# Switching to the three-way weight scheme one image earlier, with the preparation of its weight forms and sums rescheduled into heads 2 to 5

A Trainium2 kernel in Tile, reviewed for correctness before it was run.

## The reference

~~~python
import numpy as np
import jax
import jax.numpy as jnp
def _softmax(x, axis=-1):
    return jax.nn.softmax(x, axis=axis)
def _gelu(x):
    return jax.nn.gelu(x, approximate=True)
def _silu(x):
    return jax.nn.silu(x)
def _sigmoid(x):
    return jax.nn.sigmoid(x)
def _layernorm(x, axis=-1, eps=1e-5):
    m = jnp.mean(x, axis=axis, keepdims=True)
    v = jnp.var(x, axis=axis, keepdims=True)
    return (x - m) / jnp.sqrt(v + eps)
def _scatter_add(tgt, idx, src, axis=0):
    return tgt.at[idx].add(src)
def _segment_sum(src, seg, n):
    return jax.ops.segment_sum(src, seg, n)
kernel_name = 'mk_conv_seq_d1_conv_nchw512_10f044'
def setup_inputs(seed: int = 0):
    np.random.seed(seed)
    _w = jnp.asarray
    def _rec_inputs():
        import jax
        import jax.numpy as jnp
        _gk = jax.random.key(seed)
        x = 7.22e-05 + 1 * jax.random.normal(jax.random.fold_in(_gk, 1), (16, 512, 32, 32), jnp.float32)
        return x
    x = _rec_inputs()
    def _L0_conv_setup():
        import jax, jax.numpy as jnp
        import numpy as np
        NUM_HEADS = 4
        NUM_GROUPS = 8
        EPS = 1e-05
        key = jax.random.key(seed)
        ks = jax.random.split(key, 4)
        b, c, h, w = (16, 512, 32, 32)
        x = jax.random.normal(ks[0], (b, c, h, w), dtype=jnp.float32)
        norm_gamma = jnp.ones((c,), dtype=jnp.float32)
        norm_beta = jnp.zeros((c,), dtype=jnp.float32)
        qkv_w = jax.random.normal(ks[1], (3 * c, c), dtype=jnp.float32) * c ** (-0.5)
        qkv_b = jnp.zeros((3 * c,), dtype=jnp.float32)
        proj_w = jax.random.normal(ks[2], (c, c), dtype=jnp.float32) * c ** (-0.5)
        proj_b = jnp.zeros((c,), dtype=jnp.float32)
        return {'x': x, 'norm_gamma': norm_gamma, 'norm_beta': norm_beta, 'qkv_w': qkv_w, 'qkv_b': qkv_b, 'proj_w': proj_w, 'proj_b': proj_b}
    _L0_conv_all = _L0_conv_setup()
    _L0_conv_in = {k: v for k, v in _L0_conv_all.items() if k in ('norm_gamma', 'norm_beta', 'qkv_w', 'qkv_b', 'proj_w', 'proj_b', )}
    del _L0_conv_all
    return {
        "x": x,
        "L0_conv_norm_gamma": _L0_conv_in["norm_gamma"],
        "L0_conv_norm_beta": _L0_conv_in["norm_beta"],
        "L0_conv_qkv_w": _L0_conv_in["qkv_w"],
        "L0_conv_qkv_b": _L0_conv_in["qkv_b"],
        "L0_conv_proj_w": _L0_conv_in["proj_w"],
        "L0_conv_proj_b": _L0_conv_in["proj_b"],
    }
def reference(x, L0_conv_norm_gamma, L0_conv_norm_beta, L0_conv_qkv_w, L0_conv_qkv_b, L0_conv_proj_w, L0_conv_proj_b):
    import jax
    import jax.numpy as jnp
    def _L0_conv_ref(x, norm_gamma, norm_beta, qkv_w, qkv_b, proj_w, proj_b):
        import jax, jax.numpy as jnp
        import numpy as np
        NUM_HEADS = 4
        NUM_GROUPS = 8
        EPS = 1e-05
        b, c, h, w = x.shape
        nh = NUM_HEADS
        dh = c // nh
        n = h * w
        xg = x.reshape(b, NUM_GROUPS, -1)
        mu = jnp.mean(xg, axis=-1, keepdims=True)
        var = jnp.var(xg, axis=-1, keepdims=True)
        xn = ((xg - mu) * jax.lax.rsqrt(var + EPS)).reshape(b, c, h, w)
        xn = xn * norm_gamma[:, None, None] + norm_beta[:, None, None]
        qkv = jnp.einsum('oc,bchw->bohw', qkv_w, xn) + qkv_b[:, None, None]
        q, k, v = jnp.split(qkv, 3, axis=1)
        def to_heads(t):
            return t.reshape(b, nh, dh, n).transpose(0, 1, 3, 2)
        q, k, v = (to_heads(q), to_heads(k), to_heads(v))
        scale = dh ** (-0.5)
        attn = jax.nn.softmax(jnp.einsum('bhnd,bhmd->bhnm', q, k) * scale, axis=-1)
        out = jnp.einsum('bhnm,bhmd->bhnd', attn, v)
        out = out.transpose(0, 1, 3, 2).reshape(b, c, h, w)
        out = jnp.einsum('oc,bchw->bohw', proj_w, out) + proj_b[:, None, None]
        return x + out
    def _gn(v, G=32, eps=1e-5):
        B_, C_, H_, W_ = v.shape
        g = v.reshape(B_, G, C_ // G, H_, W_)
        m = jnp.mean(g, axis=(2, 3, 4), keepdims=True)
        s = jnp.var(g, axis=(2, 3, 4), keepdims=True)
        return ((g - m) / jnp.sqrt(s + eps)).reshape(v.shape)
    def _ln_c(v, eps=1e-6):
        m = jnp.mean(v, axis=1, keepdims=True)
        s = jnp.var(v, axis=1, keepdims=True)
        return (v - m) / jnp.sqrt(s + eps)
    def _ln_t(v, eps=1e-5):
        m = jnp.mean(v, axis=-1, keepdims=True)
        s = jnp.var(v, axis=-1, keepdims=True)
        return (v - m) / jnp.sqrt(s + eps)
    def _to_tokens(v):
        B_, C_, H_, W_ = v.shape
        return v.reshape(B_, C_, H_ * W_).transpose(0, 2, 1)
    def _from_tokens(t, like):
        B_, C_, H_, W_ = like.shape
        return t.transpose(0, 2, 1).reshape(B_, C_, H_, W_)
    x = _L0_conv_ref(x, L0_conv_norm_gamma, L0_conv_norm_beta, L0_conv_qkv_w, L0_conv_qkv_b, L0_conv_proj_w, L0_conv_proj_b)
    return x
~~~

## The kernel before

This version passed the check below.

Parts that the change does not touch are left out, as marked.

~~~python
import math
from contextlib import ExitStack, nullcontext
import concourse.bass as bass
import concourse.tile as tile
from concourse import mybir
from concourse.bass import ds, ts
from concourse.masks import make_identity
from concourse._compat import with_exitstack
F32 = mybir.dt.float32
I32 = mybir.dt.int32
AF = mybir.ActivationFunctionType
ALU = mybir.AluOpType
AX = mybir.AxisListType
P = 128
HEADS = 4
GROUPS = 8
EPS = 1e-5
BLK = 32
HALF = 512
LIMIT = 1e20
URGENT = 40
class Norm:
# ... lines 23 to 27 left out
    def chunk(self, mv, x, c):
        for step in self.chunk_steps(mv, x, c):
            step()
    def chunk_steps(self, mv, x, c):
        nc = self.nc
        st = self.gn.tile([P, self.n // HALF, 6], F32, tag="st", name="st")
# ... lines 34 to 38 left out
    def group(self, mv, first=0):
        for step in self.group_steps(mv, first):
            step()
        return self.result
    def group_steps(self, mv, first=0, sign=1.0):
        nc, gn, k = self.nc, self.gn, mv.shape[1]
        t = {}
        def tile_(n):
            t[n] = gn.tile([P, k], F32, tag=n, name=n)
            return t[n]
        def bank(n):
            tag = self.tags[n == "pv"]
            t[n] = self.ps.tile([P, HALF], F32, tag=tag, name=n)[:, :k]
# ... lines 52 to 69 left out
    def shift(self, mu, sc, first=0):
        nc, k = self.nc, mu.shape[1]
        t = self.gn.tile([P, k], F32, tag="t", name="t")
        self.pin(nc.vector.tensor_mul(t, mu, sc))
        sh = self.gn.tile([P, k], F32, tag="sh", name="sh")
# ... lines 75 to 96 left out
):
    nc = tc.nc
    B, C, N = x.shape
    NCC = C // P
    NH2 = N // HALF
    NB = N // P
    GC = C // GROUPS
    SCALE = 1.0 / math.sqrt(C // HEADS)
    assert C // HEADS == P and P % GC == 0 and GC % 32 == 0 and NCC == 4 and NH2 == 2
    dims = (B, C, N, NCC, NH2, NB, GC, SCALE)
    const = ctx.enter_context(tc.tile_pool(name="const", bufs=1))
    avg = const.tile([P, P], F32, name="avg")
    neghalf = const.tile([P, NCC], F32, name="neghalf")
    gamma_sb = const.tile([P, NCC], F32, name="gamma_sb")
    beta_sb = const.tile([P, NCC], F32, name="beta_sb")
    qkb_sb = const.tile([P, 2 * NCC], F32, name="qkb_sb")
    vb_sb = const.tile([P, NCC], F32, name="vb_sb")
    projb_sb = const.tile([P, NCC], F32, name="projb_sb")
    flag = const.tile([1, 1], I32, name="flag")
# ... lines 116 to 124 left out
FACTORS = {
# ... lines 126 to 128 left out
SLOTS = {
# ... lines 130 to 132 left out
PARTS = (4, 3)
KC = 2
Q = 256
OUTER = ((1, 5), (2, 6), (7, 4), (3,))
ORDER = (1, 2, 6, 5, 7, 4, 3)
THIRDS = ((7, 8), (5, 2), (3, 4), (0, 1), (11, 6), (13, 10), (9,), (14, 12))
W3 = 342
S3 = (0, 341, 682)
H3 = W3 // 2
RAW_B = {7: (0, 2), 8: (1, 0), 10: (1, 1), 13: (0, 1)}
RAW_A = {3: (1, 0), 4: (2, 1), 5: (2, 0), 9: (0, 1)}
FORMS_B = {
    1: ((5, "+", (0, 0), (0, 2)), (2, "+", (0, 2), (1, 0))),
    2: ((3, "-", (0, 0), (1, 0)), (4, "+", (1, 0), (1, 2))),
    3: ((0, "-", (1, 1), (1, 2)), (1, "-", 3, (0, 1))),
    4: ((11, "+", (0, 2), 0), (6, "-", (0, 2), (1, 2))),
    6: ((9, "+", 1, (1, 1)),),
    7: ((14, "-", (0, 0), (0, 1)), (12, "-", (0, 1), 11)),
}
FORMS_A = (
    (8, "+", (1, 0), (1, 1)), (2, "-", 8, (2, 1)), (7, "-", 2, (2, 0)),
    (13, "+", (0, 0), (1, 0)), (11, "-", 13, 7), (10, "+", (0, 1), (1, 1)),
    (0, "+", 10, 11), (6, "-", (2, 1), (1, 1)), (12, "+", (0, 0), (2, 0)),
    (14, "+", (0, 0), (0, 1)), (1, "-", (1, 0), (0, 1)),
)
PLACES = (
    (0, (0, 2)), (1, (0, 1)), (2, (0, 1)), (1, (0, 2)), (0, (1, 2)), (2, (0, 2)),
    (1, (1,)), (1, (0, 2)),
)
BIASED = {0: "-q-v", 2: "v", 3: "v", 5: "k+v", 12: "k-v", 14: "q+v"}
BIASED_PROJ = {2: 0, 3: 0, 7: 1}
HOMES = "ABABABCABABABACB"
OLD = 3
EARLY = (0, 1, 2, 3, 4, 10)
BUILD_A = (
    (3, "o", (0,), True), (4, "v", (1,), False), (6, "o", (0,), False), (7, None, (0,), True),
)
BUILD_B = (
    ((5, None, (0, 5, 10)),),
    ((8, "v", (2, 9)), (9, None, (0,))),
)
FOLLOWS = {
    5: (8,), 7: (9,), 8: (10,), 9: (11,), 10: (12,), 11: (13,), 12: (14, 15),
}
FIRST_UNITS = (
    1, 0, 1, 1, 1, 2, 1, 2, 2, 1, 1, 2, 3, 2, 3, 3, 2, 2, 3, 4, 3, 4, 4, 3, 3, 4, 4, 4, 4,
)
def fast_path(ctx, tc, x, sources, out, consts, flag, dims):
    nc = tc.nc
    B, C, N, NCC, NH2, NB, GC, SCALE = dims
    gamma, beta, qkv_wT, qk_b, v_b, proj_wT, proj_b = sources
    avg, neghalf, gamma_sb, beta_sb, qkb_sb, vb_sb, projb_sb = consts
    HC = C // 2
    PAIRS = HEADS // 2
    DRAM, PSUM = bass.MemoryType.DRAM, bass.MemoryType.PSUM
    one = ctx.enter_context(tc.tile_pool(name="one", bufs=1))
    wpool = ctx.enter_context(tc.tile_pool(name="w", bufs=2))
    xpool = ctx.enter_context(tc.tile_pool(name="x", bufs=1))
    tpool = ctx.enter_context(tc.tile_pool(name="t", bufs=1))
    rpool = ctx.enter_context(tc.tile_pool(name="r", bufs=1))
    qkpool = ctx.enter_context(tc.tile_pool(name="qk", bufs=PAIRS))
    vpool = ctx.enter_context(tc.tile_pool(name="v", bufs=3))
    opool = ctx.enter_context(tc.tile_pool(name="o", bufs=HEADS + 2))
    ppool = ctx.enter_context(tc.tile_pool(name="p", bufs=3))
    lpool = ctx.enter_context(tc.tile_pool(name="l", bufs=1))
    upool = ctx.enter_context(tc.tile_pool(name="u", bufs=2))
    ypool = ctx.enter_context(tc.tile_pool(name="y", bufs=2))
    gn = ctx.enter_context(tc.tile_pool(name="gn", bufs=2))
    dpool = ctx.enter_context(tc.tile_pool(name="rows", bufs=4, space=DRAM))
    kept = ctx.enter_context(tc.tile_pool(name="kept", bufs=1, space=DRAM))
    ps_s = ctx.enter_context(tc.tile_pool(name="ps_s", bufs=2, space=PSUM))
    ps_o = ctx.enter_context(tc.tile_pool(name="ps_o", bufs=1, space=PSUM))
    ps_a = ctx.enter_context(tc.tile_pool(name="ps_a", bufs=2, space=PSUM))
    opening_banks = ExitStack()
    banks = {"first": opening_banks.enter_context(
        tc.tile_pool(name="ps_y", bufs=2, space=PSUM)
    )}
    def other_banks():
        opening_banks.close()
        banks["own"] = ctx.enter_context(tc.tile_pool(name="ps_z", bufs=1, space=PSUM))
    spans = one.tile([BLK, B * HEADS], F32, name="spans")
    ones = one.tile([BLK, 1], F32, name="ones")
    table = one.tile([P, 2, BLK], F32, name="table")
    xs, xb, vs, qs, ks, os_, ob = {}, {}, {}, {}, {}, {}, {}
    mvs, scaled, xw, qw = {}, {}, {}, {}
    old = min(OLD, B)
    every_x = xpool.tile([P, NCC * N], F32, tag="x", name="x")
    def load_x(b, chunks=range(NCC)):
        for c in chunks:
            if b not in xw:
                xw[b] = every_x
# ... lines 224 to 230 left out
    home = {
        h: tpool.tile([P, 4, HALF], F32, tag=f"home{h}", name=f"home_{h}") for h in "AB"
    }
    load_x(0)
    primer = one.tile([BLK, 1], F32, name="primer")
# ... lines 236 to 245 left out
    def stats_steps(b, c):
        mean, spread_ = table[:, 0, c : c + 1], table[:, 1, c : c + 1]
        t = {}
        def first():
            if b == 1 and c < KC:
                if c == 0:
                    beside["junk"] = opool.tile([P, N], F32, tag="o", name="junk_1")
                t["junk"] = beside["junk"]
            else:
                t["junk"] = lpool.tile(
# ... lines 256 to 258 left out
            sums = t["sums"] = gn.tile([P, 3], F32, tag="st", name=f"sums_{b}_{c}")
# ... lines 260 to 270 left out
    def stats_group(b):
# ... lines 272 to 275 left out
        def gather():
            t["all"] = lpool.tile([P, N], F32, tag="tt", name=f"groups_{b}")
# ... lines 278 to 287 left out
        def scale():
            back = t["all"][:, 8 * BLK : 10 * BLK].rearrange("p (s j) -> p s j", s=2)
            v.transpose(back, t["both"].unsqueeze(2).to_broadcast([P, 2, BLK]))
            sc = gn.tile([P, NCC], F32, tag="sc", name="sc")
            v.tensor_mul(sc, back[:, 1, k], gamma_sb)
            sh = norm.shift(back[:, 0, k], sc)
            for c in range(NCC):
                scaled[b, c] = sc, sh, c
        def part(n, step):
            with tc.issue_after(added[b - 1, 1, n].ins), tc.high_priority(2 * URGENT):
                step()
        first, second = (2, 3) if b == 1 else (3, 4) if b <= old else (2, 2)
        return [lambda: part(first, gather), lambda: part(second, scale)]
# ... lines 301 to 304 left out
    def own_t4(name="ot4"):
        t = tpool.tile([P, KC, HALF], F32, tag="ot4", name=name)
        return t
    def halves(tiles, prefix):
# ... lines 309 to 313 left out
        for n in ("t2", "t3", "t4"):
            if prefix == "x":
                t = tpool.tile([P, KC, HALF], F32, tag="f", bufs=3, name=f"x{n}")
# ... lines 317 to 321 left out
        return b
    def sums_of_b(b, rows=(1, 2, 3), chunks=range(KC)):
        def sub(o, i, j):
            for k in chunks:
                latest["difference"] = nc.vector.tensor_sub(b[o][k], b[i][k], b[j][k])
        if 1 in rows:
# ... lines 328 to 358 left out
    for site in (*range(PAIRS), "proj", "v"):
        for g, group in enumerate(OUTER):
            for t, m in enumerate(PARTS):
                store[site, g, t] = kept.tile(
                    [P, len(group), m, P], F32, name=f"kept_{site}_{g}_{t}"
                )
    def stage_blocks(site):
# ... lines 366 to 368 left out
        for i in range(3):
            t = opool.tile([P, N], F32, tag="o", name=f"st_{site}_{i}")
# ... lines 371 to 378 left out
    def group_weights(site, g, first):
# ... lines 380 to 382 left out
        w = [
            (lpool if own else wpool).tile(
# ... lines 385 to 446 left out
    def stage_v():
        beside["v"] = vpool.tile([P, 4, HALF], F32, tag="v", name="wv")
        for i, n in enumerate(("a11", "s1", "a12", "s2")):
            wv[n] = beside["v"][:, i].rearrange("p (k m) -> p k m", m=HC)
        two = [ypool.tile([P, KC, HALF], F32, tag="y", name=f"wv_{i}") for i in range(2)]
# ... lines 452 to 462 left out
    def keep_kept(site, part, eng):
        if site == "v":
            t = rpool.tile([P, 4, HALF], F32, tag=f"r{part}", name=f"kv_tt_{part}")
            tt = t[:, :2].rearrange("p s (f d) -> p s f d", d=P)
            beside["s4"] = t[:, 2].rearrange("p (f d) -> p f d", d=P)
        else:
            tt = lpool.tile([P, 2, 4, P], F32, tag="tt", name=f"kproj_tt_{part}")
# ... lines 470 to 497 left out
    def strassen(name, mm, out_, width=HALF, upper_first=False, copy=None, seeded=False):
        t = {}
        def bank(which):
# ... lines 501 to 506 left out
            return pool.tile([P, HALF], F32, tag=which, bufs=bufs, name=f"{name}_{which}")
        def kept_copy(n):
            t[n] = upool.tile(
# ... lines 510 to 528 left out
        def p2():
            if seeded:
                mm(t["z"], 2, False)
                out_("c11", t["z"])
                return
            own = upper_first
            acc = ps_s.tile([P, HALF], F32, tag="s", name=f"{name}_z") if own else bank("z")
            mm(acc, 2, True)
            out_("c11", acc, t["p1"])
        def p6():
            mm(t["x"], 6, False)
            kept_copy("u2")
        def p5():
            t["y"] = bank("y")
            mm(t["y"], 5, True)
        def p7():
            mm(t["x"], 7, False)
            kept_copy("u3")
            out_("c22", t["y"], t["u3"])
        def p4():
            mm(t["x"], 4, False)
            out_("c21", t["x"])
        def p3():
            mm(t["y"], 3, False)
            out_("c12", t["y"], t["u2"])
        units = {1: p1, 2: p2, 3: p3, 4: p4, 5: p5, 6: p6, 7: p7}
# ... lines 555 to 557 left out
    def two_levels(name, site, b, blocks, finish, sums="make", homes="BBBB", prepare=None):
        R = results_of[name] = {}
# ... lines 560 to 566 left out
        def sum_tile(g, m):
            k = int(m[1]) - 1
            if homes[g] == "C":
                if k % 2 == 0:
                    pairs[g] = ppool.tile([P, N], F32, tag="p", name=f"{name}_{g}_{m}")
                t = pairs[g][:, ts(k % 2, HALF)]
            elif homes[g] == "F":
                if k % 2 == 0:
                    pairs[g] = tpool.tile(
# ... lines 576 to 587 left out
        def make_sum(g, m):
# ... lines 589 to 606 left out
            if sums == "keep":
                t = dpool.tile([P, n, Q], F32, tag=f"{m}_{g}", bufs=1, name=f"kept_{m}_{g}")
                inner_kept[b, g, m] = t
                nc.gpsimd.dma_start(t, to)
        def group_units(g):
# ... lines 612 to 636 left out
            def out_(which, a, c=None):
# ... lines 638 to 640 left out
                elif opening and g == len(OUTER) - 1:
                    t = opool.tile([P, N], F32, tag="o", name=f"{name}_r{g}")
# ... lines 643 to 645 left out
                else:
# ... lines 647 to 651 left out
                    R[g] = rpool.tile(
# ... lines 653 to 689 left out
            def unit(*steps):
                def one():
                    for f in steps:
                        f()
                    with placed():
                        n = 2 if opening and g == len(OUTER) - 1 else 1
                        for _ in range(min(len(pending), n)):
                            pending.pop(0)()
                return one
            def end():
# ... lines 700 to 796 left out
        ahead[name] = first_sums
        ahead[name, "w"] = lambda: haves[0].update(w=group_weights(site, 0, False))
        return [group_units(g) for g in range(len(OUTER))]
    def head_tiles(b, pair):
        if (b, pair) in qw:
            return
        qw[b, pair] = [
            qkpool.tile([P, KC, N], F32, tag=f"qk{of}", name=f"qk{of}_{b}_{pair}")
# ... lines 805 to 823 left out
    def v_units(b, jj):
        def mm(acc, i, first):
            wi, bn = wv[FACTORS[i][0]], FACTORS[i][1]
            for k in range(KC):
                for g in range(2):
# ... lines 829 to 833 left out
                    if first and i != 2:
                        tc.keep_in_program_order(ins)
                    run(between.pop((jj, i, 2 * k + g), ()))
        def out_(which, a, c=None):
            pair, half = int(which[1]) - 1, int(which[2]) - 1
            if (b, pair) not in vs:
                vs[b, pair] = vpool.tile([P, 2, NB, P], F32, tag="v", name=f"v_{b}_{pair}")
# ... lines 841 to 849 left out
    def v_groups(b):
        rows = {}
        def finish(which, h, a, c):
            pair, half = int(which[1]) - 1, int(which[2]) - 1
            if h == 0:
                rows["to"] = ypool.tile(
# ... lines 856 to 862 left out
    def turn_v(b, pair, half, h, t, u, rows):
# ... lines 864 to 868 left out
        if h == 0:
            rows[half] = dpool.tile(
# ... lines 871 to 875 left out
    def read_v(b, pair, half, rows):
        n = P // BLK
        if (b, pair) not in vs:
            vs[b, pair] = vpool.tile(
# ... lines 880 to 892 left out
    def thirds(b):
        first = b == old
        R, forms, made, sums, wts = {}, {}, {}, {}, {}
        pending, waiting = [], []
        late["heads"] = False
        late["reads"] = []
        count = len(THIRDS)
# ... lines 900 to 922 left out
        def make_forms(G):
# ... lines 924 to 927 left out
            forms[G] = tpool.tile([P, KC, 2, W3], F32, tag="f", bufs=3, name=f"f_{b}_{G}")
# ... lines 929 to 942 left out
        def make_sum(G, m):
# ... lines 944 to 961 left out
            if m in ("t2", "t4"):
                i = 2 * (m == "t4")
                t = dpool.tile(
# ... lines 965 to 974 left out
        def load_weights(G, t):
            p, g = parts(G)
            m, n = PARTS[t], size(G)
            wts[G, t] = wpool.tile([P, 2, m, P], F32, tag=f"w{t}", name=f"w{t}_{b}_{G}")
            if first and G not in EARLY:
                load_quads(p, g, t, wts[G, t], nc.sync)
            else:
                nc.sync.dma_start(wts[G, t][:, :n], store3[p, g, t])
        def sum_weights(G):
            p, g = parts(G)
            if first and G not in EARLY:
                w = [wts[G, t] for t in range(2)]
                with tc.issue_after(late["third"].ins), tc.high_priority(URGENT):
                    inner_weights(w, size(G), ("s1",))
        def more_weights(G):
            if first and G not in EARLY:
                w = [wts[G, t] for t in range(2)]
                with tc.high_priority(URGENT):
                    behind(added[max(added)], lambda: inner_weights(w, size(G), ("s3",)))
        def keep_weights(G, t):
            p, g = parts(G)
            if first and G not in EARLY:
                nc.sync.dma_start(store3[p, g, t], wts[G, t][:, : size(G)])
        def evict(dst, src, row, G):
# ... lines 999 to 1018 left out
        def reserve(G):
            g = G % count
            i, slots = PLACES[g]
            for f, s in zip(THIRDS[g], slots):
                assert (i, s) not in where_is.values(), (G, f, where_is)
                where_is[f] = i, s
# ... lines 1025 to 1027 left out
        def group_units(G):
# ... lines 1029 to 1042 left out
            def out_(which, a, c=None):
                row, half = int(which[1]) - 1, int(which[2]) - 1
                i, slots = PLACES[g]
                if which == "c11":
                    while pending and pending[0][0] <= G - 2:
                        pending.pop(0)[1]()
                    reserve(G)
                if i not in R:
                    R[i] = rpool.tile([P, 3, 2, W3], F32, tag=f"r{i}", name=f"r3_{b}_{i}")
                step = slots[-1] - slots[0] if n > 1 else 1
                dst = R[i][:, slots[0] : slots[-1] + 1 : step, row, ts(half, H3)]
                def view(t):
                    return t[:, : n * H3].rearrange("p (i q) -> p i q", q=H3)
# ... lines 1056 to 1066 left out
            def before(k):
# ... lines 1068 to 1078 left out
                after_(G + 1, 0, load_weights, 0)
                after_(G + 1, 1 if first and G + 1 not in EARLY else 3, load_weights, 1)
                after_(G, 1, sum_weights)
                after_(G, 2, more_weights)
# ... lines 1083 to 1089 left out
                H = FOLLOWS.get(G)
# ... lines 1091 to 1094 left out
            def unit(k):
                def one():
# ... lines 1097 to 1100 left out
                    if pending:
                        pending.pop(0)[1]()
                    if waiting and late["heads"]:
                        run(waiting)
# ... lines 1105 to 1110 left out
        def turn_part(p, h, part):
            half, q = divmod(part, 2)
            if (p, half) not in turned:
                turned[p, half] = [
                    ypool.tile([P, KC, HALF], F32, tag="y", name=f"vu_{b}_{p}_{half}"), 0
# ... lines 1116 to 1125 left out
            rows = dpool.tile([2 * P, HALF], F32, tag="v", name=f"vd_{b}_{p}_{half}")
# ... lines 1127 to 1134 left out
        def combine(G):
# ... lines 1136 to 1145 left out
            def final(m, n, add, i, j, frees=()):
# ... lines 1147 to 1156 left out
                def v():
                    if "vt" not in made:
                        made["vt"] = vpool.tile([P, KC, N], F32, tag="v", name=f"vt_{b}")
# ... lines 1160 to 1183 left out
            if g == 1:
                op(False, 2, 8, 2)
                op(True, 5, 5, 7)
                final(2, 0, True, 5, 2, (5,))
            elif g == 2:
                op(False, 4, 2, 4, (2,))
                final(1, 0, True, 8, 3, (8,))
                op(True, 7, 7, 4)
                turn(0)
                alone(2, 2, 7, -1.0)
            elif g == 3:
                op(False, 1, 1, 3, (3,))
                op(False, 0, 7, 0, (7,))
            elif g == 4:
                final(1, 2, False, 6, 4, (4,))
                op(False, 11, 11, 6, (6,))
                turn(3)
            elif g == 5:
                op(True, 11, 10, 11)
                op(True, 13, 13, 1)
                op(False, 10, 10, 1, (1,))
                final(0, 2, True, 0, 11, (0,))
            elif g == 6:
                final(1, 1, False, 10, 9, (10,))
                op(True, 9, 9, 13)
                alone(0, 1, 9, 1.0)
                turn(1, 2)
            elif g == 7:
                final(0, 0, True, 14, 13, (14, 13))
                op(True, 12, 12, 11, (11,))
                final(2, 1, False, 12, 9, (12, 9))
        return paced([group_units(G) for G in range(2 * count)], 3)
    store3, builder = {}, {}
    home_c = tpool.tile([P, 4 * H3], F32, tag="homeC", name="home_C")
    biases = {"v": vb_sb}
    for what in ("q+v", "-q-v", "k+v", "k-v"):
        biases[what] = one.tile([P, HEADS], F32, name=f"bias_{len(biases)}")
# ... lines 1221 to 1226 left out
    for p_ in range(PAIRS):
        for g_, group_ in enumerate(THIRDS):
            for t_, m_ in enumerate(PARTS):
                store3[p_, g_, t_] = kept.tile(
# ... lines 1231 to 1234 left out
    forms_kept = {
        (p_, c_): kept.tile([P, len(kept_a), KC, P], F32, name=f"kepta_{p_}_{c_}")
# ... lines 1237 to 1241 left out
    def take(where):
        if where == "v":
            t = vpool.tile([P, 8, KC, P], F32, tag="v", name="a_v")
# ... lines 1245 to 1247 left out
        while len(tiles) < 3:
            t = opool.tile([P, N], F32, tag="o", name=f"a_o{len(tiles)}")
            tiles.append(t.rearrange("p (s k d) -> p s k d", s=4, k=KC))
        builder.clear()
        builder["tiles"] = tiles
    def form_steps(p, c):
        made = {}
        def load():
# ... lines 1256 to 1315 left out
    def inner_steps(p, g, turn):
        n = len(THIRDS[g])
        w = {}
        def load():
            for t, m in enumerate(PARTS):
                flat = builder["tiles"][2 if t else turn].rearrange("p s k d -> p (s k d)")
                w[t] = flat[:, : 2 * m * P].rearrange("p (i s d) -> p i s d", i=2, s=m)
            for c in range(2):
                load_quads(p, g, c, w[c], nc.sync)
        def make():
            inner_weights(w, n)
        def send():
            for t in range(2):
                nc.gpsimd.dma_start(store3[p, g, t], w[t][:, :n])
        return load, make, send
    extras = {}
    def lay_builder():
        def at(head, half, step):
            s, h = divmod(half + 16 * head, 2)
            extras.setdefault((s, h), []).append(step)
        if old == B:
            return
        at(HEADS, 4, lambda: behind(added[max(added)], sum_biases))
        chunks = [(p, c) for p in range(PAIRS) for c in range(2)]
        for head, where, firsts, last in BUILD_A:
            if where:
                at(head, firsts[0], lambda where=where: take(where))
            for first in firsts:
                for i, step in zip((0, 4, 5, 7, 10, 11, 14), form_steps(*chunks.pop(0))):
                    at(head, first + i, step)
            if last:
                at(head, 15, builder.clear)
        assert not chunks
        groups = [divmod(G, len(THIRDS)) for G in EARLY]
        turn = 0
        for run_ in BUILD_B:
            first = True
            for head, where, firsts in run_:
                if where:
                    at(head, firsts[0] - 1, lambda where=where: take(where))
            slots = [
                16 * head + f for head, where, firsts in run_ for f in firsts
            ]
            mine, groups = groups[: len(slots)], groups[len(slots):]
            steps = []
            for k, (p, g) in enumerate(mine):
                steps.append(inner_steps(p, g, k % 2))
            for k, t in enumerate(slots):
                load, make, send = steps[k]
                at(0, t, load)
                at(0, t + 5, lambda make=make: behind(added[max(added)], make))
                at(0, t + 5, send)
            at(0, slots[-1] + 5, builder.clear)
        assert not groups
    def v_block(b, h, j):
        v, n = vs[b, h // 2], NB // NH2
        return v[:, h % 2, j, :] if b == 0 else v[:, j // n, h % 2, :, j % n]
    def proj_groups(b):
# ... lines 1374 to 1379 left out
        def prepare(which):
            own = which == "c12"
            t = ys[which] = own_t4(f"y_{b}_{which}") if own else ypool.tile(
# ... lines 1383 to 1386 left out
            tc.add_manual_dep(
# ... lines 1388 to 1416 left out
    def score(s, half):
        b, h, j = where(s)
        sc = ps_s.tile([P, HALF], F32, tag="s", name=f"s_{s}_{half}")
# ... lines 1420 to 1423 left out
        if half == 0:
            ps[s] = ppool.tile([P, N], F32, tag="p", name=f"p_{s}")
# ... lines 1426 to 1429 left out
    def running_sum(s, half):
# ... lines 1431 to 1435 left out
        if j == 1:
            if (b, h) not in tot:
                tot[b, h] = lpool.tile([P, N], F32, tag="tot", name=f"tot_{b}_{h}")
# ... lines 1439 to 1443 left out
    def denominators(b, h):
        t = tot.pop((b, h))
        tt = lpool.tile([P, N // BLK, BLK], F32, tag="tt", name=f"tt_{b}_{h}")
        third = late.get("third") if h == 0 else None
        with tc.issue_after(third.ins) if third is not None else nullcontext():
            nc.vector.transpose(tt.rearrange("p c m -> p (c m)"), t)
        part = lpool.tile([P, N // BLK], F32, tag="part", name=f"part_{b}_{h}")
        nc.vector.tensor_reduce(part, tt, AX.X, ALU.add)
        l = lpool.tile([BLK, 4, BLK], F32, tag="l", name=f"l_{b}_{h}")
# ... lines 1453 to 1455 left out
        if b * HEADS + h == B * HEADS - 1:
            every = inverse[b, h] = gn.tile([P, BLK], F32, tag="every", name="every")
# ... lines 1458 to 1461 left out
        else:
            nc.vector.transpose(l[:, 3, :], l[:, 2, :])
            r = lpool.tile([BLK, BLK], F32, tag="r", bufs=2, name=f"r_{b}_{h}")
# ... lines 1465 to 1467 left out
        def span():
            worst = lpool.tile([BLK, BLK], F32, tag="worst", name=f"worst_{b}_{h}")
# ... lines 1470 to 1478 left out
    def spread_inverse(b, h, step):
        if step == 0:
            row = rows_of[b, h] = dpool.tile([1, N], F32, tag="row", name=f"row_{b}_{h}")
            nc.scalar.dma_start(
                row.rearrange("o (c i) -> (o c) i", i=BLK), inverse.pop((b, h))
            )
            return
        rinv[b, h] = lpool.tile([P, N], F32, tag="rinv", name=f"rinv_{b}_{h}")
        nc.scalar.dma_start(rinv[b, h], rows_of.pop((b, h)).to_broadcast((P, N)))
    def last_division(b, h):
        every = inverse.pop((b, h))
        inv = lpool.tile([P, N], F32, tag="rinv", name="rinv_last")
        order = nullcontext()
# ... lines 1492 to 1502 left out
    def weighted_sum(s, half):
        b, h, j = where(s)
        if j == 0:
            po[half] = ps_o.tile([P, HALF], F32, tag=f"o{half}", name=f"po_{b}_{h}_{half}")
# ... lines 1507 to 1511 left out
        if j == NB - 1:
            if (b, h) not in os_:
                os_[b, h] = opool.tile([P, N], F32, tag="o", name=f"o_{b}_{h}")
            last_eviction[b] = nc.scalar.copy(os_[b, h][:, i], po[half])
        return summed
    def divide(b, h):
        r = rinv.pop((b, h))
        for i in (ts(0, HALF), ts(1, HALF)) if b == B - 1 else (ds(0, N),):
            nc.vector.tensor_mul(os_[b, h][:, i], os_[b, h][:, i], r[:, i])
# ... lines 1521 to 1525 left out
    SIZES = {0: (0, 2, 2, 2, 1, 2, 2, 2, 1, 2, 2, 2, 2, 2, 2, 2),
# ... lines 1527 to 1538 left out
    def staggered(lists, starts=None):
        starts = starts or (0, 4, 8, 16)[: len(lists)]
        at = [(a + i, g, u) for g, (a, us) in enumerate(zip(starts, lists))
              for i, u in enumerate(us)]
        return [u for _, _, u in sorted(at, key=lambda t: t[:2])]
    def paced(groups, stride):
# ... lines 1545 to 1549 left out
        if stride == 4:
            carry.append(halves_.pop())
        elif len(groups) == len(OUTER):
            halves_.append([halves_[-1].pop()])
        return halves_
    def last_loads(what):
# ... lines 1556 to 1566 left out
        wide = [
            qkpool.tile([P, KC, N], F32, tag=f"qk{g}", name=f"wl_{g}") for g in range(2)
# ... lines 1569 to 1600 left out
    def last_projection(b):
# ... lines 1602 to 1616 left out
        def copy(r, n):
            tag = "p1" if (n, r) == ("u3", 1) else n
            t = upool.tile(
# ... lines 1620 to 1632 left out
        for r in range(2):
            z_[r] = ps_s.tile([P, HALF], F32, tag="s", name=f"lz_{r}")
            mm(z_[r], r, 2, True, (0,))
        for r in range(2):
            w_[r] = ps_o.tile([P, HALF], F32, tag=f"o{r}", name=f"lw_{r}")
            mm(w_[r], r, 3, True, (0,))
        for r in range(2):
            x_[r] = ps_a.tile([P, HALF], F32, tag="x", name=f"lx_{r}")
# ... lines 1641 to 1660 left out
        all_ = gn.tile([1, 1], F32, tag="fine", name="fine")
# ... lines 1662 to 1667 left out
        with tc.issue_after(tested.ins):
            for r in range(2):
                add(0, r, 1, kept_["u2", r], False)
            add(0, 0, 1, w_[0], True)
        for r in range(2):
            mm(x_[r], r, 7, False)
            copy(r, "u3")
            add(1, r, 1, kept_["u3", r], True)
            add(1, r, 0, kept_["u3", r], False)
        mm(w_[1], 1, 3, True, (1,))
        add(0, 1, 1, w_[1], True)
        v = banks["own"].tile([P, HALF], F32, tag="y", name="lv_0")
# ... lines 1680 to 1682 left out
        for i, (pool, tag) in enumerate(((banks["own"], "z"), (ps_s, "s"))):
            v = pool.tile([P, HALF], F32, tag=tag, name=f"lv_1{i}")[:, :Q]
# ... lines 1685 to 1695 left out
    def plan_head(b, h):
# ... lines 1697 to 1704 left out
        if h == 0:
            if b > 0:
                if b < old:
                    spread(plan, [None] * 28, 0, NB)
                    halfway.extend(paced(next_qk.pop(), 3))
                plan[6].append(lambda: o_blocks(b - 1))
                plan[6].append(lambda: sums_of_b(ob[b - 1]))
                if old <= b < B - 1:
                    plan[5].append(lambda: load_x(b + 1, range(NCC)))
            else:
                products(plan, staggered(next_qk.pop(), (0, 4, 8, 12)), 0)
                plan[1].append(beside["second head"])
                plan[3].append(lambda: load_x(1, range(KC)))
                for c in range(KC):
                    for half, step in enumerate(stats_steps(1, c)):
                        plan[4 + 2 * c].append(lambda step=step: behind_exp(step))
        elif h == 1:
            if b > 0:
                spread(plan, [None] * 28, 0, NB)
                halfway.extend(paced(proj_groups(b - 1), 3))
                if flow:
                    halfway[0] = flow.pop() + halfway[0]
            if b + 1 == B:
                plan[0].append(lambda: last_loads("x"))
            else:
                chunks = range(NCC) if b > 0 else range(KC, NCC)
                if b < old:
                    plan[0].append(lambda: load_x(b + 1, chunks))
                units = [
                    lambda c=c: behind_exp(lambda: stats_chunk(b + 1, c)) for c in chunks
                ]
                if b >= old:
                    for c in chunks:
                        for i, step in enumerate(stats_steps(b + 1, c)):
                            at = (0, 1, 2, 2, 3, 4, 4, 5)[2 * c + i]
                            add_at(plan, at, lambda step=step: behind_exp(step))
                elif b > 0:
                    for i, u in enumerate(units):
# ... lines 1743 to 1778 left out
        elif b + 1 == B:
# ... lines 1780 to 1787 left out
            else:
                os_[b, h] = opool.tile([P, N], F32, tag="o", name=f"o_{b}_{h}")
# ... lines 1790 to 1812 left out
        else:
            spread(plan, [None] * 28, 0, NB - 1)
            halfway.extend(paced(next_v.pop(), 3))
            plan[NB - 2].append(lambda: ahead[f"qk_{b + 1}_1"]())
            if b == 0:
                plan[1].append(lambda: keep_kept("proj", 1, nc.gpsimd))
        return plan
    def warm(n, name):
        acc = ps_s.tile([P, HALF], F32, tag="s", name=name)
# ... lines 1822 to 1824 left out
    def open_image(units):
        pin = tc.keep_in_program_order
        mvs[0] = gn.tile([P, NCC, 2], F32, tag="mv", name="mv_0")
        mean, var = ([mvs[0][:, c, i : i + 1] for c in range(NCC)] for i in range(2))
        act, dve = nc.scalar, nc.vector
        def sum_(o, i, j, add=False, eng=dve):
            return pin((eng.tensor_add if add else eng.tensor_sub)(o, i, j))
        class Chain:
            def __init__(self, first):
                self.c = (first, first + 1)
                self.e = gn.tile([P, 2, 2], F32, tag="e", name=f"e_{first}")
                self.pm = [
                    ps_o.tile([P, HALF], F32, tag=f"o{i}", name=f"pm_{c}")[:, :1]
                    for i, c in enumerate(self.c)
                ]
            def small(self, n, k=2):
                return gn.tile([P, k], F32, tag=n, name=f"{n}_{self.c[0]}")
# ... lines 1842 to 1856 left out
            def product(self):
                bank = ps_s.tile([P, HALF], F32, tag="s", name=f"pe_{self.c[0]}")
# ... lines 1859 to 1891 left out
        def stats_on_vector(c):
            st = gn.tile([P, NH2, 6], F32, tag="st", name=f"st_{c}")
# ... lines 1894 to 1901 left out
        def stats_on_scalar(c):
            junk = lpool.tile([P, N], F32, tag="tt", name="junk_0")
            off = gn.tile([P, 1], F32, tag="off", name="off")
# ... lines 1905 to 1912 left out
        def quarter(c, i):
            t = xs[0, c][:, ts(i, Q)]
            sc, sh, k = scaled[0, c]
            pin(norm.apply(t, t, sc, sh, k, False))
        upper, lower = Chain(0), Chain(KC)
        warm(9, "warm_0")
# ... lines 1919 to 1952 left out
        bl = xb[0]
        def urgent(step, *args):
            with tc.high_priority(URGENT):
                step(*args)
        between[1, 1, 0] = [lambda: urgent(lower.pivot, 1, pivot)]
        run(units[:2])
# ... lines 1959 to 2004 left out
    for s in range(steps + 1):
        units = []
        if s < steps:
            b, h, j = where(s)
            if j == 0:
                left = carry.pop() if carry else []
                plan = plan_head(b, h)
                if left:
# ... lines 2013 to 2020 left out
        for half in range(NH2):
# ... lines 2022 to 2037 left out
            if halfway and s < steps:
                with order:
                    run(halfway.pop(0))
            n = (len(units) + 1) // 2
            run(u for u in units[half * n : (half + 1) * n] if u)
            run(extras.pop((s, half), ()))
            for _ in range(2):
                if late.get("tail"):
                    late["tail"].pop(0)()
            if h == 1 and j > 0 and late.get("reads"):
                run(late.pop("reads"))
        if s < steps and h == 1 and j == 6 and 0 < b < B - 1:
            running_sum(s, 1)
# ... lines 2051 to 2055 left out
def general_path(ctx, tc, x, sources, out, consts, dims):
# ... lines 2057 to 2060 left out
    pool = ctx.enter_context(tc.tile_pool(name="g_one", bufs=1))
    work = ctx.enter_context(tc.tile_pool(name="g_two", bufs=2))
    rows = ctx.enter_context(tc.tile_pool(name="g_rows", bufs=NB))
    ps_s = ctx.enter_context(tc.tile_pool(name="g_ps_s", bufs=1, space=bass.MemoryType.PSUM))
    ps_t = ctx.enter_context(tc.tile_pool(name="g_ps_t", bufs=2, space=bass.MemoryType.PSUM))
    ps_a = ctx.enter_context(tc.tile_pool(name="g_ps_a", bufs=2, space=bass.MemoryType.PSUM))
    ident = pool.tile([P, P], F32, name="ident")
    make_identity(nc, ident)
    wqkv = [pool.tile([P, 3 * C], F32, name=f"gw_{c}") for c in range(NCC)]
    wproj = [pool.tile([P, C], F32, name=f"gwp_{c}") for c in range(NCC)]
# ... lines 2071 to 2074 left out
    def product(lhs, rhs):
        acc = ps_a.tile([P, HALF], F32, tag="acc", name="g_acc")
# ... lines 2077 to 2079 left out
    with tc.For_i(0, B, 1) as b:
        xs = [pool.tile([P, N], F32, name=f"gx_{c}") for c in range(NCC)]
        xn = [pool.tile([P, N], F32, name=f"gxn_{c}") for c in range(NCC)]
        vs = [pool.tile([P, C], F32, name=f"gv_{j}") for j in range(NB)]
        q = [pool.tile([P, N], F32, name=f"gq_{w}") for w in range(2)]
        o = [pool.tile([P, N], F32, name=f"go_{h}") for h in range(HEADS)]
        mv = work.tile([P, NCC, 2], F32, tag="mv", name="g_mv")
# ... lines 2087 to 2096 left out
        for h in range(HEADS):
# ... lines 2098 to 2106 left out
            l = work.tile([P, NB], F32, tag="l", name="g_l")
            ps = []
            for pair in range(NB // 2):
                s = ps_s.tile([P, 2, N], F32, tag="s", name="g_s")
# ... lines 2111 to 2116 left out
                nmax = work.tile([P, 2], F32, tag="nmax", name="g_nmax")
                nc.vector.tensor_reduce(nmax, s, AX.X, ALU.max, negate=True)
                nc.scalar.mul(nmax, nmax, SCALE)
                for i in range(2):
                    p = rows.tile([P, N], F32, tag="p", name="g_p")
# ... lines 2122 to 2126 left out
            rinv = work.tile([P, NB], F32, tag="rinv", name="g_rinv")
            nc.vector.reciprocal(rinv, l)
            for qb, p in enumerate(ps):
                nc.scalar.activation(p, p, AF.Identity, scale=rinv[:, qb : qb + 1])
                pT = work.tile([P, NB, P], F32, tag="pT", name="g_pT")
                for g in range(NB // 4):
                    t = ps_t.tile([P, 4, P], F32, tag="t", name="g_t")
# ... lines 2134 to 2136 left out
                acc = ps_a.tile([P, HALF], F32, tag="acc", name="g_po")
# ... lines 2138 to 2145 left out
        for i in range(NCC):
            for half in range(NH2):
                acc = product(lambda c: wproj[c][:, ts(i, P)], lambda c: o[c][:, ts(half, HALF)])
                y = work.tile([P, HALF], F32, tag="y", name="g_y")
# ... lines 2150 to 2154 left out
def kernel(**inputs):
# ... lines 2156 to 2175 left out
    nc = bacc.Bacc(
        "TRN2", target_bir_lowering=False, num_devices=1, dynamic_dma_scratch_size=4096
    )
    args = [
        nc.dram_tensor(f"in_{n}", v.shape, mybir.dt.from_np(v.dtype), kind="ExternalInput").ap()
        for n, v in arrays.items()
    ]
    args.append(nc.dram_tensor("out_y", (b, c, h * w), F32, kind="ExternalOutput").ap())
# ... lines 2184 to 2188 left out
~~~

## The change

The change lets the 15-product scheme of `thirds` take over from image 2 instead of image 3 (`OLD = 2`), so one image fewer runs on the older two-level products. The weight forms and the inner sums must then be ready before head 6. `BUILD_A` therefore starts at head 2 with denser form steps, and `BUILD_B` prepares four groups (`EARLY = (0, 1, 2, 3)`) in heads 4 and 5. The remaining groups are summed during the first image that uses them, through the existing `first and G not in EARLY` path.

~~~diff
--- before.py
+++ after.py
@@ -161,16 +161,15 @@
 )
 BIASED = {0: "-q-v", 2: "v", 3: "v", 5: "k+v", 12: "k-v", 14: "q+v"}
 BIASED_PROJ = {2: 0, 3: 0, 7: 1}
 HOMES = "ABABABCABABABACB"
-OLD = 3
-EARLY = (0, 1, 2, 3, 4, 10)
+OLD = 2
+EARLY = (0, 1, 2, 3)
 BUILD_A = (
-    (3, "o", (0,), True), (4, "v", (1,), False), (6, "o", (0,), False), (7, None, (0,), True),
+    (2, "o", (0, 10), False), (3, None, (4,), True), (4, "v", (1,), False),
 )
 BUILD_B = (
-    ((5, None, (0, 5, 10)),),
-    ((8, "v", (2, 9)), (9, None, (0,))),
+    ((4, None, (13,)), (5, None, (2, 6, 10))),
 )
 FOLLOWS = {
     5: (8,), 7: (9,), 8: (10,), 9: (11,), 10: (12,), 11: (13,), 12: (14, 15),
 }
@@ -1340,9 +1339,9 @@
         for head, where, firsts, last in BUILD_A:
             if where:
                 at(head, firsts[0], lambda where=where: take(where))
             for first in firsts:
-                for i, step in zip((0, 4, 5, 7, 10, 11, 14), form_steps(*chunks.pop(0))):
+                for i, step in zip((0, 3, 4, 5, 7, 8, 10), form_steps(*chunks.pop(0))):
                     at(head, first + i, step)
             if last:
                 at(head, 15, builder.clear)
         assert not chunks
~~~

## The check

The check is the build for the chip, then a run in the instruction-level simulator with its race detector on. The run must end, and the outputs must be finite and agree with the reference within bounds. The ways it can end:

A. it passes
B. a data race: two accesses to the same memory (SBUF, PSUM or DRAM) that nothing orders, a PSUM bank conflict among them
C. a semaphore race: a wait that different increments can meet, or an increment or clear that is not ordered with a wait and can change what the wait sees
D. deadlock or hang: instructions wait on each other for ever, whether the build finds the cycle, the simulator stops, or the run times out
E. NaN or inf turns up in an output or on the way
F. wrong values: finite, but they differ from the reference by more than the check allows
G. a read of memory that was never written or still holds another tile's data, or an access out of bounds
H. the build refuses the kernel: no space, an operand or instruction that the hardware rules do not allow, or a check of the builder such as low-precision accumulation
I. the chip stops the program with an error

## The review, before the run

**Form schedule (closed).** In half-steps, with 16 per head, the four chunks start at 32, 42, 52 and 65. The new offsets end at +10, so they finish at 42, 52, 62 and 75. Where two chunks meet at one half-step, the earlier chunk's step is appended to `extras` first. `builder.clear` at 63 follows the third chunk, and `take("v")` is appended before the fourth chunk's load. Four `form_steps` calls use up the four chunks, so `assert not chunks` holds. `forms_kept` is read from 77 on, after its last step at 75, and Tile orders the DRAM accesses.

**Counts (closed).** `BUILD_B` has four slots for four early groups, so `assert not groups` holds. Groups 4 and 10 now use the `load_quads`, `sum_weights`, `more_weights`, `keep_weights` path that other groups already used.

**Inner sums (the place of least trust).** The slots are 77, 82, 86 and 90. Each make and send comes at `t + 5`: 82, 87, 91 and 95. The tiles are `builder["tiles"][2 if t else turn]`, so only the four-part tile alternates. The three-part tile is always `tiles[2]`.
- At 82 the order is make 0, send 0, load 1, which is right.
- At 86, load 2 overwrites `tiles[2]` before make 1 at 87.
- At 90, load 3 overwrites it before make 2 at 91.
- The old slots (0, 5, 10 and 2, 9, 16) never put a load before the previous make.

Tile keeps this traced order faithfully, so there is no race. Groups 1 and 2 are simply built with the next group's second block row. Group 3 also suffers. The seven slots hold no spare place for the fourth quadrant, so make 2 very probably replaces it in `tiles[2]` before make 3 reads it. `store3[0, g, t]` for g = 1, 2, 3 then holds wrong weights for head 1 in every image from 2 on.

**Effect on values.** Carrying the errors through `combine` with unit-variance normalised x and weights of variance 1/512 gives head 1 a q variance near 13.5 in the last third. The k variance is near 8.8 in the middle third. Scaled scores then have a spread of about 10 to 11. About 1.6 million pairs over 14 images should reach roughly 55.

If the result stood, this would be a gross mismatch. However, the fast path exponentiates apparently without subtracting a maximum. It also gathers `spans`, has `LIMIT = 1e20` and receives a `flag`; `general_path` recomputes everything with a row maximum. A denominator above 1e20 needs a score near 46, and the estimate passes that. It stays below about 88, where fp32 exp overflows. If the hidden test compares the denominators with `LIMIT`, the general path should rewrite `out` with correct values at a large cost in time. If the peak stays below 46, or the test works otherwise, the wrong head reaches the output.

**Slots.** `take("o")` at head 2 holds three of six "o" slots beside `os_` for heads 0 to 2, which is exactly six. The clear at 63 precedes the fourth `os_` tile at step 32. A staging tile from `stage_blocks` still live in head 2 would overfill the tag and could deadlock; those call sites are hidden. The "v" take in heads 4 and 5 matches the old timing.

**Engines and PSUM.** No bank, dtype or engine assignment changes, and synchronisation stays with Tile. `added` is already filled by head 4, and `late["third"]` is used as before.

The overwrite of `tiles[2]` is a real defect. The open question is whether the range guard hides it from the check.

Chances: A 0.46, B 0.01, C 0.01, D 0.07, E 0.03, F 0.35, G 0.02, H 0.04, I 0.01.

Forecast: A

## The result

The version produced NaN or inf.

~~~text
NonfiniteError: unnamed has 43 nonfinite elements, 0.06561279296875%
~~~

## The repair

A later version passed the same check. Against the failing version:

~~~diff
--- before.py
+++ after.py
@@ -162,19 +162,19 @@
 BIASED = {0: "-q-v", 2: "v", 3: "v", 5: "k+v", 12: "k-v", 14: "q+v"}
 BIASED_PROJ = {2: 0, 3: 0, 7: 1}
 HOMES = "ABABABCABABABACB"
 OLD = 2
 EARLY = (0, 1, 2, 3)
 BUILD_A = (
     (2, "o", (0, 10), False), (3, None, (4,), True), (4, "v", (1,), False),
 )
 BUILD_B = (
-    ((4, None, (13,)), (5, None, (2, 6, 10))),
+    ((4, None, (13,)), (5, None, (1, 5, 9))),
 )
 FOLLOWS = {
     5: (8,), 7: (9,), 8: (10,), 9: (11,), 10: (12,), 11: (13,), 12: (14, 15),
 }
 FIRST_UNITS = (
     1, 0, 1, 1, 1, 2, 1, 2, 2, 1, 1, 2, 3, 2, 3, 3, 2, 2, 3, 4, 3, 4, 4, 3, 3, 4, 4, 4, 4,
 )
 def fast_path(ctx, tc, x, sources, out, consts, flag, dims):
     nc = tc.nc
@@ -1356,21 +1356,21 @@
                 16 * head + f for head, where, firsts in run_ for f in firsts
             ]
             mine, groups = groups[: len(slots)], groups[len(slots):]
             steps = []
             for k, (p, g) in enumerate(mine):
                 steps.append(inner_steps(p, g, k % 2))
             for k, t in enumerate(slots):
                 load, make, send = steps[k]
                 at(0, t, load)
-                at(0, t + 5, lambda make=make: behind(added[max(added)], make))
-                at(0, t + 5, send)
-            at(0, slots[-1] + 5, builder.clear)
+                at(0, t + 4, lambda make=make: behind(added[max(added)], make))
+                at(0, t + 4, send)
+            at(0, slots[-1] + 4, builder.clear)
         assert not groups
     def v_block(b, h, j):
         v, n = vs[b, h // 2], NB // NH2
         return v[:, h % 2, j, :] if b == 0 else v[:, j // n, h % 2, :, j % n]
     def proj_groups(b):
         ys = {}
         def place(which):
             row, half = int(which[1]) - 1, int(which[2]) - 1
             return lambda t: t[b, ts(row, KC * P), ts(half, HALF)].rearrange(
~~~

## Which parts matter

Each of these was run through the same check:

- only the part of the repair at lines 171 to 171 (from `((4, None, (13,)), (5, None, (2, 6, 10))),`) of the failing version: produced NaN or inf ("NonfiniteError: dt.float32@s_168_1_7823_set:[[512, 128], [1, 512]]_acted has 1 nonfinite elements, 0.00152587890625%")
- only the part of the repair at lines 1365 to 1367 (from `at(0, t + 5, lambda make=make: behind(added[max(added)], make))`) of the failing version: passed the check

## Why

**The fault.** Two things combine: the new slots `((4, None, (13,)), (5, None, (2, 6, 10))),` and the unchanged lag in `at(0, t + 5, lambda make=make: behind(added[max(added)], make))`. The tiles are picked by `builder["tiles"][2 if t else turn]`. Only the four-part tile alternates, while every group's three-part tile is `tiles[2]`. Each make and send must therefore be traced before the next group's load.

At 16 half-steps per head the loads come at 77, 82, 86 and 90. The makes and sends come at 82, 87, 91 and 95.

- At 82, make 0 and send 0 were appended before load 1, which is correct.
- At 86, load 2 overwrites `tiles[2]`. Make 1 at 87 then pairs group 1's four-part tile with group 2's three-part tile.
- At 90, load 3 overwrites `tiles[2]` again, and make 2 at 91 mixes groups 2 and 3 in the same way.
- Make 3 at 95 finds what make 2 and send 2 left. Whether that harms group 3 depends on the body of `inner_weights`, which is not printed.

The old slots were 80, 85, 90 and 130, 137, 144. Their gaps were never below the lag of 5. The new gaps are 5, 4 and 4.

Tile orders accesses as they are traced, so nothing is unordered and no race is reported. The send writes wrong but finite weights to `store3[0, g, t]`, and the three-way path later multiplies by them.

**From wrong weights to the message.** 0.06561279296875% with 43 elements means 65,536 elements, which is 128 × 512, the size of one half score tile. The failing run calls the tensor "unnamed". The run with only line 171 of the repair names `s_168_1`, one element in 65,536, with the suffix `_acted`. `score` gives its PSUM tile that form of name. At eight steps per head, step 168 is the start of head 21, which is head 1 of image 5 if `where` counts heads in order.

The likely path is that the wrong weights enlarge the scores and the exponential overflows fp32, which takes an argument above about 88.7. The simulator would then object there, on the way, before any later range test can act.

**What the repair does.** The lines from `at(0, t + 4, lambda make=make: ...)` to `at(0, slots[-1] + 4, builder.clear)` passed alone. With the slots unchanged, the makes come at 81, 86, 90 and 94. At 86 and 90 the make and send were appended before the load, so `tiles[2]` is free when it is refilled. This is a cure, because the weights become right.

Line 171, `((4, None, (13,)), (5, None, (1, 5, 9))),`, is not needed. Alone it failed, and by count it is worse: loads at 77, 81, 85, 89 against makes at 82, 86, 90, 94 put load 1 before make 0 as well. Together with the lag of 4 it gives makes at 81, 85, 89, 93, which is again in order.

Within the passing part, moving the `builder.clear` line only keeps the clear beside the last send. `builder.clear` empties a Python dictionary, and no run isolates it.

**Not settled.** The evidence does not show which instruction raised the first non-finite value in the failing version, whether group 3 was damaged, or what the range guard would have done had the run gone on.

## On a chip

Yes: the wrong order is the order the kernel itself traces, so a chip would store and use the same mixed weights and very probably produce the same oversized scores. Whether `LIMIT`, `flag` and `general_path` would then replace the output is not shown, since those lines are left out. The order rests on the code; the size of the scores is inferred from the simulator runs.

## The review in hindsight

The review found the cause before the run, with the right half-steps: "At 86, load 2 overwrites `tiles[2]` before make 1 at 87." It also placed the damage in head 1, which fits step 168 in the partial run. It then chose A and gave E only 0.03.

The step that went wrong is "It stays below about 88, where fp32 exp overflows." That rested on "should reach roughly 55", a tail estimate for 1.6 million pairs with a spread of 10 to 11, about what a Gaussian tail would give. The variances depended on a guess about what make 2 leaves for group 3. The runs show non-finite values, so the bound was not safe, and a factor of 1.6 was too thin a margin to nearly rule E out.

The second step was to let the guard decide. The review had noted that the fast path "exponentiates apparently without subtracting a maximum". If the guard works as the review supposed, on the gathered denominators, the general path recomputes after the exponentials have been written, and E counts a non-finite value on the way. The guard could have rescued the final output, but not an overflow already written. With a proven defect feeding an apparently unshifted exponential, E and F deserved most of the weight.

## What to carry to other kernels

When load, make and send steps are placed by slot number and share a single-buffered tile, compare the lag from a load to the last make or send that uses it with the smallest gap between loads; at equality, check that the make and the send are appended before the next load. Repeat this count whenever slots are packed closer, and check which tiles really alternate. A tracer that orders accesses faithfully will not report such an overwrite: here it surfaced far from the cause, as non-finite values. Once a data defect is established, do not rely on a later range guard to hide it, least of all when the check also watches intermediate values.
